# A change to a kernel

A Trainium2 kernel in Tile. Each change is traced through the code before it is run; then its result is given, and at the end why.

## The inputs

From the reference program:

~~~python
kernel_name = 'mk_seq_postln_d2_jaxref_r8_359c28'
~~~

The reference program's inputs, by name, type and shape:

~~~text
L0_attn_x: float32 [4, 512, 256]
L0_attn_Wq: float32 [256, 256]
L0_attn_Wk: float32 [256, 256]
L0_attn_Wv: float32 [256, 256]
L0_attn_Wp: float32 [256, 256]
L0_attn_bp: float32 [256]
L0_ffn_router_w: float32 [256, 8]
L0_ffn_router_b: float32 [8]
L0_ffn_expert_w: float32 [8, 256, 256]
L0_ffn_expert_b: float32 [8, 256]
L0_ffn_out_w: float32 [256, 256]
L0_ffn_out_b: float32 [256]
L1_attn_w_q: float32 [256, 2048]
L1_attn_w_kv: float32 [256, 1024]
L1_attn_w_dense: float32 [2048, 256]
L1_ffn_router_w: float32 [8, 256]
L1_ffn_w1: float32 [1024, 256]
L1_ffn_b1: float32 [1024]
L1_ffn_w2: float32 [256, 1024]
L1_ffn_b2: float32 [256]
~~~

## The kernel

This version passes the check below.

~~~python
from contextlib import ExitStack
import concourse.bass as bass
import concourse.tile as tile
from concourse import mybir
from concourse._compat import with_exitstack
F32 = mybir.dt.float32
F32R = mybir.dt.float32r
BF16 = mybir.dt.bfloat16
U32 = mybir.dt.uint32
AF = mybir.ActivationFunctionType
ALU = mybir.AluOpType
AX = mybir.AxisListType
PSUM = bass.MemoryType.PSUM
DRAM = bass.MemoryType.DRAM
P = 128
NB = 4
T = 512
E = 256
NT = NB * T
NTILE = NT // P
H0 = 16
D0 = 16
NE = 8
H1 = 16
G1 = 4
FF = 1024
CAP = 64
EPS = 1e-5
NEG = -3.0e38
SC0 = 0.25
SC1 = 128.0 ** -0.5
def split(nc, hi, lo, src):
    nc.scalar.copy(hi, src)
    nc.vector.tensor_tensor(lo, src, hi.bitcast(F32), ALU.subtract)
def split_sb(nc, hi, lo, src):
    nc.vector.tensor_copy(hi, src)
    nc.vector.tensor_tensor(lo, src, hi.bitcast(F32), ALU.subtract)
@with_exitstack
def kernel_body(
    ctx: ExitStack,
    tc: tile.TileContext,
    x, xT, wqkvT, wpT, bp,
    rw0, rb0, ew, eb, ow, ob,
    wq, wkv, wd,
    rw1T, w1T, b1c, w2T, b2,
    ident_d, maskT_d, mask1_d, blk_d, sel_d, tri_d, iota_d,
    out,
):
    nc = tc.nc
    PE, ACT, DVE, POOL, SP = nc.tensor, nc.scalar, nc.vector, nc.gpsimd, nc.sync
    cp = ctx.enter_context(tc.tile_pool(name="cp", bufs=1))
    lnp = ctx.enter_context(tc.tile_pool(name="lnp", bufs=2))
    dr = ctx.enter_context(tc.tile_pool(name="dr", bufs=2, space=DRAM))
    ident = cp.tile([P, P], F32, name="ident")
    identb = cp.tile([P, P], BF16, name="identb")
    mask1 = cp.tile([P, 2, P], BF16, name="mask1")
    blk = cp.tile([64, T], BF16, name="blk")
    sel = cp.tile([64, 2, P], BF16, name="sel")
    tri = cp.tile([P, P], BF16, name="tri")
    onesb = cp.tile([P, P], BF16, name="onesb")
    iota = cp.tile([P, NE], F32, name="iota")
    half = cp.tile([P, 4], F32, name="half")
    def consts(st, maskT):
        SP.dma_start(ident, ident_d)
        POOL.memset(half, -0.5)
        DVE.memset(onesb, 1.0)
        DVE.memset(maskT, 0.0)
        m0, m1, tr = st[:, 0:128], st[:, 128:256], st[:, 256:384]
        bk = st[0:64, 384:896]
        se = st[0:64, 896:1152].rearrange("p (a q) -> p a q", a=2)
        SP.dma_start(m0, maskT_d)
        SP.dma_start(m1, mask1_d)
        SP.dma_start(bk, blk_d)
        SP.dma_start(se, sel_d)
        SP.dma_start(tr, tri_d)
        SP.dma_start(iota, iota_d[None, :].to_broadcast([P, NE]))
        POOL.tensor_copy(identb, ident)
        DVE.tensor_copy(maskT[:, 384:512], m0)
        DVE.tensor_copy(mask1[:, 0, :], m1)
        DVE.tensor_copy(mask1[:, 1, :], m1)
        DVE.tensor_copy(blk, bk)
        DVE.tensor_copy(sel, se)
        DVE.tensor_copy(tri, tr)
    X = cp.tile([P, NTILE, E], F32, name="X")
    R = [cp.tile([P, 2, 4, 16], F32, name=f"R{i}") for i in range(2)]
    for r in R:
        DVE.memset(r, NEG)
    def bcast(src, n, pool, name):
        t = pool.tile([P, n], F32, name=name)
        SP.dma_start(t, src[None, :].to_broadcast([P, n]))
        return t
    def layernorm(b, src, dst, tag):
        st = lnp.tile([P, 4, 6], F32, tag="st", name=f"st{tag}{b}")
        mv = lnp.tile([P, 4, 2], F32, tag="mv", name=f"mv{tag}{b}")
        rs = lnp.tile([P, 4], F32, tag="rs", name=f"rs{tag}{b}")
        for t in range(4):
            DVE.bn_stats(st[:, t, :], src[:, t, :])
            DVE.bn_aggr(mv[:, t, :], st[:, t, :])
        POOL.tensor_scalar(rs, mv[:, :, 1], EPS, 0.0, ALU.add, ALU.add)
        POOL.tensor_tensor(rs, rs, half, ALU.pow)
        for t in range(4):
            DVE.tensor_scalar(dst[:, t, :], src[:, t, :], mv[:, t, 0:1], rs[:, t:t + 1],
                              ALU.subtract, ALU.mult)
    def transpose_batch(b, xh, xl, psp, tag):
        for c in range(2):
            ps = psp.tile([P, T], F32, tag=tag, name=f"tp{b}{c}")
            for t in range(4):
                PE.transpose(ps[:, t * P:(t + 1) * P], X[:, 4 * b + t, c * P:(c + 1) * P], ident)
            split(nc, xh[:, c, :], xl[:, c, :], ps)
    def mm3(ps, lh, ll, rh, rl, start, stop):
        PE.matmul(ps, lh, rh, start=start, stop=False)
        PE.matmul(ps, lh, rl, start=False, stop=False)
        PE.matmul(ps, ll, rh, start=False, stop=stop)
    def shift_rows(r, rtp, tag, zp, name):
        r2 = zp.tile([P, 32], F32, tag="r2", name=f"r2{name}")
        DVE.tensor_reduce(r2.rearrange("p (h k) -> p h k", h=2),
                          r.rearrange("p h s k -> p h k s"), AX.X, ALU.max)
        rt = rtp.tile([P, T], F32, tag=tag, name=f"rt{name}")
        PE.transpose(rt[0:32, 0:P], r2, ident)
        mn = zp.tile([32, 32], F32, tag="mn", name=f"mn{name}")
        DVE.tensor_reduce(mn, rt[0:32, 0:P].rearrange("p (q i) -> p i q", i=32), AX.X, ALU.max, negate=True)
        mb = zp.tile([64, 32], BF16, tag="mb", name=f"mb{name}")
        DVE.tensor_copy(mb[0:32, :], mn)
        DVE.tensor_tensor(mb[32:64, :], mn, mb[0:32, :], ALU.subtract)
        z = zp.tile([64, T], BF16, tag="z", name=f"z{name}")
        DVE.tensor_tensor(z.rearrange("p (k i) -> p k i", i=32), blk.rearrange("p (k i) -> p k i", i=32),
                          mb[:, None, :].to_broadcast([64, 16, 32]), ALU.mult)
        return z
    with ExitStack() as s0:
        wp0 = s0.enter_context(tc.tile_pool(name="wp0", bufs=1))
        wph = wp0.tile([P, 2, E], F32R, name="wph")
        wpl = wp0.tile([P, 2, E], F32R, name="wpl")
        zz = wp0.tile([2, P], F32, name="zz")
        DVE.memset(zz, 0.0)
        NBUF = 4
        QS = [wp0.tile([P, 2048], F32R, name=f"QS{i}") for i in range(NBUF)]
        KS = [wp0.tile([P, 2048], F32R, name=f"KS{i}") for i in range(NBUF)]
        QR = wp0.tile([48, H0, P], F32, name="QR")
        KR = wp0.tile([48, H0, P], F32, name="KR")
        Vt = [wp0.tile([P, 64, 32], F32, name=f"Vt{i}") for i in range(2)]
        maskT = wp0.tile([P, T], BF16, name="maskT")
        junk = wp0.tile([P, T], BF16, name="junk")
        a2 = s0.enter_context(tc.tile_pool(name="ap02", bufs=2))
        pp = s0.enter_context(tc.tile_pool(name="pp0", bufs=7))
        psm = s0.enter_context(tc.tile_pool(name="psm0", bufs=2, space=PSUM))
        pss = s0.enter_context(tc.tile_pool(name="pss0", bufs=3, space=PSUM))
        psw = s0.enter_context(tc.tile_pool(name="psw0", bufs=2, space=PSUM))
        psv = s0.enter_context(tc.tile_pool(name="psv0", bufs=1, space=PSUM))
        sa = ExitStack()
        ap = sa.enter_context(tc.tile_pool(name="apA", bufs=1))
        wqh = ap.tile([P, 2, 768], F32R, name="wqh")
        wql = ap.tile([P, 2, 768], F32R, name="wql")
        scrs = {}
        vds = {}
        pts = {}
        rms = {}
        cts = {}
        def load_x(b):
            xt = ap.tile([P, 2, T], F32, tag="xt", name=f"xt{b}", bufs=2)
            SP.dma_start(xt, xT[:, b * T:(b + 1) * T].rearrange("(c p) t -> p c t", p=P))
            return xt
        def stageA(b):
            xt = load_x(b) if b else xt0
            xh = ap.tile([P, 2, T], F32R, tag="xh", name=f"xh{b}")
            xl = ap.tile([P, 2, T], F32R, tag="xl", name=f"xl{b}")
            split(nc, xh, xl, xt)
            yield
            scr = dr.tile([4, 2 * P, T], F32, tag="scr", name=f"scr{b}", bufs=4)
            for wi in range(2):
                for c in range(2):
                    ps = psw.tile([P, T], F32, tag="w", name=f"qk{b}{wi}{c}")
                    col = wi * E + c * P
                    for k in range(2):
                        mm3(ps, wqh[:, k, col:col + P], wql[:, k, col:col + P],
                            xh[:, k, :], xl[:, k, :], k == 0, k == 1)
                    hl = ap.tile([P, 2, T], F32R, tag="hl", name=f"hl{b}{wi}{c}")
                    split(nc, hl[:, 0, :], hl[:, 1, :], ps)
                    SP.dma_start(scr[2 * wi:2 * wi + 2, c * P:(c + 1) * P, :].rearrange("w p t -> p w t"),
                                 hl.bitcast(F32))
                    yield
            scrs[b] = scr
            vs = ap.tile([P, 4, E], F32, tag="vs", name=f"vs{b}")
            for t2 in range(2):
                ps = psw.tile([P, T], F32, tag="w", name=f"v{b}{t2}")
                for tt in range(2):
                    t = 2 * t2 + tt
                    for k in range(2):
                        mm3(ps[:, tt * E:(tt + 1) * E], xh[:, k, t * P:(t + 1) * P], xl[:, k, t * P:(t + 1) * P],
                            wqh[:, k, 2 * E:], wql[:, k, 2 * E:], k == 0, k == 1)
                ACT.copy(vs[:, 2 * t2:2 * t2 + 2, :].rearrange("p t e -> p (t e)"), ps)
                yield
            vds[b] = dr.tile([T, E], F32, tag="vd", name=f"vd{b}", bufs=4)
            SP.dma_start(vds[b].rearrange("(t p) e -> p t e", p=P), vs)
            yield
        def load_v(b):
            SP.dma_start(Vt[b % 2][:, :, 0:D0],
                         vds[b].rearrange("(k r) (c d) -> (r c) k d", r=8, d=D0))
        def load_raw(g):
            scr = scrs[g // 4]
            cols = slice(P * (g % 4), P * (g % 4) + P)
            for dst, ks in ((QR, (0, 1, 0)), (KR, (2, 2, 3))):
                for r, k in enumerate(ks):
                    SP.dma_start(dst[16 * r:16 * r + 16, :, :],
                                 scr[k, :, cols].rearrange("(c d) t -> d c t", d=D0))
        def relay(g):
            q, k = QS[g % NBUF], KS[g % NBUF]
            ACT.copy(k[0:48, :].rearrange("p (t c) -> p t c", c=16), KR.rearrange("p c t -> p t c"))
            POOL.tensor_scalar(q[0:48, :].rearrange("p (t c) -> p c t", c=16), QR, 1.0, 0.0, ALU.mult, ALU.add)
            SP.dma_start(q[64:66, :].bitcast(F32).rearrange("p (a b) -> p a b", b=P),
                         zz[:, None, :].to_broadcast([2, 16, P]))
        def maxpass(n):
            g, i = n // 4, n % 4
            q, k = QS[g % NBUF], KS[g % NBUF]
            if i == 0:
                rms[g] = a2.tile([P, 4, 4], F32, tag="rm", name=f"rm{g}")
            rm = rms[g]
            qb = lambda j: q[:, T * i + P * j:T * i + P * j + P]
            kb = lambda m: k[:, T * i:T * i + m]
            def red(j, src):
                m = P * (j + 1)
                DVE.tensor_tensor_reduce(junk[:, 0:m], src, maskT[:, T - m:T], 1.0, NEG, ALU.add, ALU.max,
                                         rm[:, i, j:j + 1])
            a = psm.tile([P, T], F32, tag="m", name=f"ma{n}")
            PE.matmul(a, qb(3), kb(512), start=True, stop=True)
            red(3, a)
            a = psm.tile([P, T], F32, tag="m", name=f"mb{n}")
            PE.matmul(a[:, 0:384], qb(2), kb(384), start=True, stop=True)
            red(2, a[:, 0:384])
            a = psm.tile([P, T], F32, tag="m", name=f"mc{n}")
            PE.matmul(a[:, 0:256], qb(1), kb(256), start=True, stop=True)
            PE.matmul(a[:, 256:512], qb(0), kb(256), start=True, stop=True)
            red(1, a[:, 0:256])
            red(0, a[:, 256:384])
        def chain(g):
            rt = psw.tile([P, T], F32, tag="w", name=f"rt{g}")
            PE.transpose(rt[0:16, 0:P], rms[g].rearrange("p h k -> p (h k)"), ident)
            hl = a2.tile([16, 2, P], F32R, tag="mhl", name=f"mhl{g}")
            DVE.tensor_scalar(hl[:, 0, :], rt[0:16, 0:P], -1.0, None, ALU.mult)
            DVE.scalar_tensor_tensor(hl[:, 1, :], rt[0:16, 0:P], -1.0, hl[:, 0, :].bitcast(F32),
                                     ALU.mult, ALU.subtract)
            for w in range(2):
                SP.dma_start(QS[g % NBUF][64 + w:65 + w, :].bitcast(F32).rearrange("o (h t) -> o h t", t=P),
                             hl[:, w, :].bitcast(F32))
        def scores0(n):
            g, i = n // 4, n % 4
            q, k = QS[g % NBUF], KS[g % NBUF]
            kk = lambda j: k[:, T * i + P * j:T * i + P * j + P]
            qq = lambda j: q[:, T * i + P * j:T * i + T]
            pt = pp.tile([P, 1280], F32, tag="pt", name=f"pt{n}")
            pts[n] = pt
            A = pss.tile([P, T], F32, tag="s", name=f"A{n}")
            PE.matmul(A, kk(0), qq(0), start=True, stop=False)
            PE.matmul(A[:, 0:P], identb, mask1[:, 0, :], start=False, stop=True)
            ACT.activation(pt[:, 0:512], A, AF.Exp, scale=SC0)
            B = pss.tile([P, T], F32, tag="s", name=f"B{n}")
            PE.matmul(B[:, 0:384], kk(1), qq(1), start=True, stop=False)
            PE.matmul(B[:, 0:P], identb, mask1[:, 0, :], start=False, stop=True)
            ACT.activation(pt[:, 512:896], B[:, 0:384], AF.Exp, scale=SC0)
            C = pss.tile([P, T], F32, tag="s", name=f"C{n}")
            PE.matmul(C[:, 0:256], kk(3), qq(2), start=True, stop=True, skip_group_check=True)
            PE.matmul(C[:, 256:512], kk(2), qq(2), start=False, stop=True, skip_group_check=True)
            PE.matmul(C[:, 128:384], identb, mask1.rearrange("p a q -> p (a q)"), start=False, stop=True,
                      skip_group_check=True)
            ACT.activation(pt[:, 896:1280], C[:, 128:512], AF.Exp, scale=SC0)
        OFF0 = (0, 512, 1024, 896)
        pvs = {}
        def pv0(g, j):
            b, hq = g // 4, g % 4
            if j == 0:
                pvs[g] = psv.tile([P, T], F32, tag="pv", name=f"pv{g}")
            pv = pvs[g]
            n = T - P * j
            for i in range(4):
                PE.matmul(pv[32 * i:32 * i + 32, P * j:T], Vt[b % 2][:, 16 * hq + 4 * i + j, :],
                          pts[4 * g + i][:, OFF0[j]:OFF0[j] + n],
                          start=(j == 0), stop=(j == 3), tile_position=(0, 32 * i))
            if j == 3:
                u = a2.tile([P, T], F32, tag="u", name=f"u{g}")
                ACT.copy(u, pv)
                if hq == 0:
                    cts[b] = (ap.tile([P, 2, T], F32, tag="ct", name=f"ct{b}", bufs=2),
                              dr.tile([H0, T], F32, tag="sd", name=f"sd{b}"))
                ct, sd = cts[b]
                for i in range(4):
                    r = 16 * ((4 * hq + i) % 8)
                    SP.dma_start(ct[r:r + 16, hq // 2, :], u[32 * i:32 * i + 16, :])
                SP.dma_start(sd[4 * hq:4 * hq + 4, :], u[16::32, :])
        ctx_s = {}
        def stageC(b, c):
            ct, sd = cts[b]
            rc = a2.tile([P, 32], F32, tag="rc", name=f"rc{b}{c}")
            SP.dma_start(rc, sd[8 * c:8 * c + 8, :].rearrange("h (a f) -> (h a) f", f=32))
            yield
            yield
            DVE.reciprocal(rc, rc)
            rd = dr.tile([8, T], F32, tag="rd", name=f"rd{b}{c}")
            SP.dma_start(rd.rearrange("h (a f) -> (h a) f", f=32), rc)
            rb = ap.tile([P, T], F32, tag="rb", name=f"rb{b}{c}", bufs=2)
            SP.dma_start(rb, rd[:, None, :].to_broadcast([8, 16, T]))
            yield
            yield
            yield
            if c == 0:
                ctx_s[b] = (ap.tile([P, 2, T], F32R, tag="nh", name=f"nh{b}"),
                            ap.tile([P, 2, T], F32R, tag="nl", name=f"nl{b}"))
            nh, nl = ctx_s[b]
            POOL.tensor_tensor(ct[:, c, :], ct[:, c, :], rb, ALU.mult)
            split(nc, nh[:, c, :], nl[:, c, :], ct[:, c, :])
            yield
            if c == 0:
                return
            for t2 in range(2):
                ps = psw.tile([P, T], F32, tag="w", name=f"wp{b}{t2}")
                for tt in range(2):
                    t = 2 * t2 + tt
                    for k in range(2):
                        mm3(ps[:, tt * E:(tt + 1) * E], nh[:, k, t * P:(t + 1) * P], nl[:, k, t * P:(t + 1) * P],
                            wph[:, k, :], wpl[:, k, :], k == 0, k == 1)
                xs = X[:, 4 * b + 2 * t2:4 * b + 2 * t2 + 2, :].rearrange("p t e -> p (t e)")
                DVE.tensor_tensor(xs, xs, ps, ALU.add)
                yield
            layernorm(b, X[:, 4 * b:4 * b + 4, :], X[:, 4 * b:4 * b + 4, :], "a")
            yield
        fillA, fillC = [], []
        def step(q):
            while q:
                try:
                    next(q[0])
                    return True
                except StopIteration:
                    q.pop(0)
            return False
        NH = NB * H0
        xt0 = load_x(0)
        for c in range(2):
            a = pp.tile([P, 1280], F32, tag="pt", name=f"wa{c}")
            SP.dma_start(a[:, 0:768], wqkvT[c * P:(c + 1) * P, :])
            split(nc, wqh[:, c], wql[:, c], a[:, 0:768])
        a = pp.tile([P, 1280], F32, tag="pt", name="wb")
        SP.dma_start(a[:, 0:512].rearrange("p (c n) -> p c n", c=2), wpT.rearrange("(c p) n -> p c n", p=P))
        wbv = a[:, 0:512].rearrange("p (c n) -> p c n", c=2)
        split(nc, wph, wpl, wbv)
        consts(pp.tile([P, 1280], F32, tag="pt", name="cst"), maskT)
        bpb = bcast(bp, E, wp0, "bpb")
        for i in range(NBUF):
            POOL.memset(QS[i].bitcast(F32), 0.0)
            POOL.memset(KS[i].bitcast(F32), 0.0)
            POOL.memset(KS[i][64:66, :].bitcast(F32), 1.0)
        for v in Vt:
            DVE.memset(v[:, :, D0:], 1.0)
        for _ in stageA(0):
            pass
        fillA = [stageA(1), stageA(2), stageA(3)]
        for n in range(-14, NH + 4):
            if (n + 10) % 4 == 0 and 0 <= n + 10 < NH:
                relay((n + 10) // 4)
            if (n + 14) % 4 == 0 and n + 14 < NH:
                load_raw((n + 14) // 4)
            if n % 16 == 12 or n == -10:
                b = max(0, n // 16 + 1)
                if b < NB:
                    load_v(b)
                    SP.dma_start(X[:, 4 * b:4 * b + 4, :],
                                 x[b * T:(b + 1) * T, :].rearrange("(t p) e -> p t e", p=P))
                    for t in range(4):
                        POOL.tensor_tensor(X[:, 4 * b + t, :], X[:, 4 * b + t, :], bpb, ALU.add)
            if 0 <= n + 6 < NH:
                maxpass(n + 6)
                if (n + 6) % 4 == 3:
                    chain((n + 6) // 4)
            if n >= 4:
                pv0(n // 4 - 1, n % 4)
            if 0 <= n < NH:
                scores0(n)
            if n < 4:
                for _ in range(2):
                    step(fillA)
            if n == 3:
                while step(fillA):
                    pass
                sa.close()
                ap = s0.enter_context(tc.tile_pool(name="apC", bufs=1))
            if n >= 4:
                g = n // 4 - 1
                if n % 4 == 3 and g % 2 == 1:
                    fillC.append(stageC(g // 4, (g % 4) // 2))
            step(fillC)
        while step(fillC):
            pass
    def top2(L, pool, tag):
        mx = pool.tile([P, 4, 8], F32, tag="mx", name=f"mx{tag}")
        ix = pool.tile([P, 4, 8], U32, tag="ix", name=f"ix{tag}")
        for t in range(4):
            DVE.max(mx[:, t, :], L[:, t, :])
            DVE.max_index(ix[:, t, :], mx[:, t, :], L[:, t, :])
        ixf = pool.tile([P, 4, 2], F32, tag="ixf", name=f"ixf{tag}")
        DVE.tensor_copy(ixf, ix[:, :, 0:2])
        oh = pool.tile([P, 2, 4, NE], F32, tag="oh", name=f"oh{tag}")
        for k in range(2):
            DVE.tensor_tensor(oh[:, k], iota[:, None, :].to_broadcast([P, 4, NE]),
                              ixf[:, :, k:k + 1].to_broadcast([P, 4, NE]), ALU.is_equal)
        return mx, oh
    def router(b, xh, xl, rh, rl, psp, tag):
        ps = psp.tile([P, T], F32, tag=tag, name=f"ro{b}")
        for t in range(4):
            for k in range(2):
                mm3(ps[:, t * NE:(t + 1) * NE], xh[:, k, t * P:(t + 1) * P], xl[:, k, t * P:(t + 1) * P],
                    rh[:, k, :], rl[:, k, :], k == 0, k == 1)
        return ps[:, 0:4 * NE].rearrange("p (t e) -> p t e", e=NE)
    with ExitStack() as s1:
        wp1 = s1.enter_context(tc.tile_pool(name="wp1", bufs=1))
        ewh = wp1.tile([P, 2, NE, E], F32R, name="ewh")
        ewl = wp1.tile([P, 2, NE, E], F32R, name="ewl")
        owh = wp1.tile([P, 2, E], F32R, name="owh")
        owl = wp1.tile([P, 2, E], F32R, name="owl")
        rwh = wp1.tile([P, 2, NE], F32R, name="rwh")
        rwl = wp1.tile([P, 2, NE], F32R, name="rwl")
        ebr = wp1.tile([65, NE * E], BF16, name="ebr")
        with tc.tile_pool(name="wst1", bufs=2) as st:
            for c in range(2):
                a = st.tile([P, NE, E], F32, tag="ea", name=f"ea{c}")
                SP.dma_start(a, ew[:, c * P:(c + 1) * P, :].rearrange("e p o -> p e o"))
                split_sb(nc, ewh[:, c], ewl[:, c], a)
            a = st.tile([P, 2, E], F32, tag="oa", name="oa")
            SP.dma_start(a, ow.rearrange("(c p) n -> p c n", p=P))
            split_sb(nc, owh, owl, a)
            a = st.tile([P, 2, NE], F32, tag="ra", name="ra")
            SP.dma_start(a, rw0.rearrange("(c p) n -> p c n", p=P))
            split_sb(nc, rwh, rwl, a)
            a = st.tile([65, NE * E], F32, tag="eb", name="eba", bufs=1)
            for i in range(3):
                SP.dma_start(a[32 * i:32 * i + 1, :], eb.rearrange("e o -> (e o)")[None, :])
            DVE.memset(ebr, 0.0)
            DVE.tensor_copy(ebr[0:1, :], a[0:1, :])
            for i in (1, 2):
                s = slice(32 * i, 32 * i + 1)
                for _ in range(i):
                    DVE.tensor_copy(ebr[s, :], a[s, :])
                    DVE.tensor_tensor(a[s, :], a[s, :], ebr[s, :], ALU.subtract)
                DVE.tensor_copy(ebr[s, :], a[s, :])
        rbb = bcast(rb0, NE, wp1, "rbb")
        obb = bcast(ob, E, wp1, "obb")
        w2 = s1.enter_context(tc.tile_pool(name="wk1", bufs=2))
        psb = s1.enter_context(tc.tile_pool(name="ps1", bufs=4, space=PSUM))
        for b in range(NB):
            xh = w2.tile([P, 2, T], F32R, tag="xh", name=f"fxh{b}")
            xl = w2.tile([P, 2, T], F32R, tag="xl", name=f"fxl{b}")
            transpose_batch(b, xh, xl, psb, "t")
            L = w2.tile([P, 4, NE], F32, tag="L", name=f"L{b}")
            DVE.tensor_tensor(L, router(b, xh, xl, rwh, rwl, psb, "t"),
                              rbb[:, None, :].to_broadcast([P, 4, NE]), ALU.add)
            mx, oh = top2(L, w2, f"f{b}")
            g = w2.tile([P, 2, 4], F32, tag="g", name=f"g{b}")
            DVE.tensor_tensor(g[:, 1], mx[:, :, 1], mx[:, :, 0], ALU.subtract)
            ACT.activation(g[:, 1], g[:, 1], AF.Exp)
            DVE.tensor_scalar(g[:, 0], g[:, 1], 1.0, None, ALU.add)
            DVE.reciprocal(g[:, 0], g[:, 0])
            DVE.tensor_tensor(g[:, 1], g[:, 1], g[:, 0], ALU.mult)
            for k in range(2):
                DVE.tensor_tensor(oh[:, k], oh[:, k], g[:, k, :, None].to_broadcast([P, 4, NE]), ALU.mult)
            gate = w2.tile([P, 4, NE], F32, tag="gate", name=f"gate{b}")
            DVE.tensor_tensor(gate, oh[:, 0], oh[:, 1], ALU.add)
            comb = w2.tile([P, 4, E], F32, tag="comb", name=f"comb{b}")
            for t in range(4):
                POOL.tensor_tensor(X[:, 4 * b + t, :], X[:, 4 * b + t, :], obb, ALU.add)
                for e2 in range(NE // 2):
                    ps = psb.tile([P, T], F32, tag="e", name=f"ex{b}{t}{e2}")
                    es = slice(2 * e2, 2 * e2 + 2)
                    PE.matmul(ps, onesb[0:65, :], ebr[:, e2 * T:(e2 + 1) * T], start=True, stop=False)
                    for k in range(2):
                        mm3(ps, xh[:, k, t * P:(t + 1) * P], xl[:, k, t * P:(t + 1) * P],
                            ewh[:, k, es, :], ewl[:, k, es, :], False, k == 1)
                    ge = w2.tile([P, 2, E], F32, tag="ge", name=f"ge{b}{t}{e2}", bufs=3)
                    ACT.activation(ge.rearrange("p a b -> p (a b)"), ps, AF.Gelu_apprx_tanh)
                    for i in range(2):
                        e = 2 * e2 + i
                        if e == 0:
                            DVE.tensor_scalar(comb[:, t, :], ge[:, i, :], gate[:, t, e:e + 1], None, ALU.mult)
                        else:
                            DVE.scalar_tensor_tensor(comb[:, t, :], ge[:, i, :], gate[:, t, e:e + 1],
                                                     comb[:, t, :], ALU.mult, ALU.add)
            ch = w2.tile([P, 2, T], F32R, tag="ch", name=f"ch{b}")
            cl = w2.tile([P, 2, T], F32R, tag="cl", name=f"cl{b}")
            for c in range(2):
                ps = psb.tile([P, T], F32, tag="t", name=f"ct{b}{c}")
                for t in range(4):
                    PE.transpose(ps[:, t * P:(t + 1) * P], comb[:, t, c * P:(c + 1) * P], ident)
                split(nc, ch[:, c, :], cl[:, c, :], ps)
            for t2 in range(2):
                ps = psb.tile([P, T], F32, tag="e", name=f"oo{b}{t2}")
                for tt in range(2):
                    t = 2 * t2 + tt
                    for k in range(2):
                        mm3(ps[:, tt * E:(tt + 1) * E], ch[:, k, t * P:(t + 1) * P], cl[:, k, t * P:(t + 1) * P],
                            owh[:, k, :], owl[:, k, :], k == 0, k == 1)
                xs = X[:, 4 * b + 2 * t2:4 * b + 2 * t2 + 2, :].rearrange("p t e -> p (t e)")
                DVE.tensor_tensor(xs, xs, ps, ALU.add)
            layernorm(b, X[:, 4 * b:4 * b + 4, :], X[:, 4 * b:4 * b + 4, :], "b")
    with ExitStack() as s2:
        wp2 = s2.enter_context(tc.tile_pool(name="wp2", bufs=1))
        wqh = wp2.tile([P, 2, H1 * P], F32R, name="wq1h")
        wql = wp2.tile([P, 2, H1 * P], F32R, name="wq1l")
        wkh = wp2.tile([P, 2, 2 * G1 * P], F32R, name="wkh")
        wkl = wp2.tile([P, 2, 2 * G1 * P], F32R, name="wkl")
        wdh = wp2.tile([P, H1, E], F32R, name="wdh")
        wdl = wp2.tile([P, H1, E], F32R, name="wdl")
        with tc.tile_pool(name="wst2", bufs=2) as st:
            for c in range(2):
                a = st.tile([P, 2048], F32, tag="a", name=f"qa{c}")
                SP.dma_start(a, wq[c * P:(c + 1) * P, :])
                split_sb(nc, wqh[:, c], wql[:, c], a)
            a = st.tile([P, 2048], F32, tag="a", name="kva")
            av = a.rearrange("p (c n) -> p c n", c=2)
            SP.dma_start(av, wkv.rearrange("(c p) n -> p c n", p=P))
            split_sb(nc, wkh, wkl, av)
            for c in range(2):
                a = st.tile([P, 2048], F32, tag="a", name=f"da{c}")
                av = a.rearrange("p (h n) -> p h n", n=E)
                SP.dma_start(av, wd[c * 1024:(c + 1) * 1024, :].rearrange("(h p) n -> p h n", p=P))
                split_sb(nc, wdh[:, 8 * c:8 * c + 8], wdl[:, 8 * c:8 * c + 8], av)
        ones32 = wp2.tile([P, 32], F32, name="ones32")
        DVE.memset(ones32, 1.0)
        w1 = s2.enter_context(tc.tile_pool(name="w12", bufs=1))
        w2 = s2.enter_context(tc.tile_pool(name="w22", bufs=2))
        zp = s2.enter_context(tc.tile_pool(name="zp2", bufs=2))
        psc = s2.enter_context(tc.tile_pool(name="psc2", bufs=1, space=PSUM))
        psw = s2.enter_context(tc.tile_pool(name="psw2", bufs=3, space=PSUM))
        st = {}
        def proj_batch(b):
            xh = w1.tile([P, 2, T], F32R, tag="xh", name=f"axh{b}")
            xl = w1.tile([P, 2, T], F32R, tag="xl", name=f"axl{b}")
            transpose_batch(b, xh, xl, psw, "w")
            st["x", b] = (xh, xl)
        def proj_v(b, g2):
            xh, xl = st["x", b]
            v = w2.tile([P, 4, 2 * P], F32, tag="v", name=f"v1{b}{g2}")
            c0 = 512 + 2 * P * g2
            for t2 in range(2):
                ps = psw.tile([P, T], F32, tag="w", name=f"vp{b}{g2}{t2}")
                for tt in range(2):
                    t = 2 * t2 + tt
                    for k in range(2):
                        mm3(ps[:, tt * 256:(tt + 1) * 256], xh[:, k, t * P:(t + 1) * P], xl[:, k, t * P:(t + 1) * P],
                            wkh[:, k, c0:c0 + 256], wkl[:, k, c0:c0 + 256], k == 0, k == 1)
                ACT.copy(v[:, 2 * t2:2 * t2 + 2, :].rearrange("p t c -> p (t c)"), ps)
            st["v", b, g2] = v
        def proj_k(b, g):
            xh, xl = st["x", b]
            kh = w2.tile([P, T], F32R, tag="kh", name=f"kh{b}{g}")
            kl = w2.tile([P, T], F32R, tag="kl", name=f"kl{b}{g}")
            ps = psw.tile([P, T], F32, tag="w", name=f"kp{b}{g}")
            for k in range(2):
                mm3(ps, wkh[:, k, g * P:(g + 1) * P], wkl[:, k, g * P:(g + 1) * P],
                    xh[:, k, :], xl[:, k, :], k == 0, k == 1)
            split(nc, kh, kl, ps)
            st["k", b, g] = (kh, kl)
        def proj_q(p):
            b, g, hp = p // 8, (p // 2) % 4, p % 2
            if p % 8 == 0:
                proj_batch(b)
            if p % 4 == 0:
                proj_v(b, g // 2)
            if p % 2 == 0:
                proj_k(b, g)
            xh, xl = st["x", b]
            qh = w2.tile([P, 2, T], F32R, tag="qh", name=f"qh{p}")
            ql = w2.tile([P, 2, T], F32R, tag="ql", name=f"ql{p}")
            for i in range(2):
                h = 4 * g + 2 * hp + i
                ps = psw.tile([P, T], F32, tag="w", name=f"qp{p}{i}")
                for k in range(2):
                    mm3(ps, wqh[:, k, h * P:(h + 1) * P], wql[:, k, h * P:(h + 1) * P],
                        xh[:, k, :], xl[:, k, :], k == 0, k == 1)
                split(nc, qh[:, i, :], ql[:, i, :], ps)
            st["q", p] = (qh, ql)
        def scores1(p, r):
            b, g = p // 8, (p // 2) % 4
            kh, kl = st["k", b, g]
            qh, ql = st["q", p]
            bk = [psc.tile([P, T], F32, tag=f"S{i}", name=f"S{p}{i}") for i in range(5)]
            def s3(o, j, q, start, stop):
                kj = slice(P * j, P * (j + 1))
                PE.matmul(o, kh[:, kj], q(qh), start=start, stop=True, skip_group_check=True)
                PE.matmul(o, kh[:, kj], q(ql), start=False, stop=True, skip_group_check=True)
                PE.matmul(o, kl[:, kj], q(qh), start=False, stop=True, skip_group_check=True)
            def tm(o, i_, n_, last=True):
                PE.matmul(o, identb, mask1 if n_ == 2 else mask1[:, 0, :], start=False, stop=True,
                          skip_group_check=True)
            def red(o, i_):
                DVE.tensor_reduce(o, i_, AX.X, ALU.max, apply_transpose=True)
            for i in range(2):
                s3(bk[i], 0, lambda q: q[:, i, :], True, False)
                tm(bk[i][:, 0:P], 0, 1)
                red(r[:, i, 0, :], bk[i].rearrange("p (k i) -> p k i", i=32))
            s3(bk[2], 1, lambda q: q[:, :, 256:512], True, True)
            red(r[:, :, 1, 8:16], bk[2].rearrange("p (h k i) -> p h k i", h=2, i=32))
            s3(bk[3][:, 0:256], 1, lambda q: q[:, :, 128:256], True, False)
            tm(bk[3][:, 0:256], 0, 2, False)
            s3(bk[3][:, 256:512], 3, lambda q: q[:, :, 384:512], False, False)
            tm(bk[3][:, 256:512], 0, 2)
            red(r[:, :, 2, 4:8], bk[3][:, 0:256].rearrange("p (h k i) -> p h k i", h=2, i=32))
            red(r[:, :, 3, 12:16], bk[3][:, 256:512].rearrange("p (h k i) -> p h k i", h=2, i=32))
            s3(bk[4], 2, lambda q: q[:, :, 256:512], True, False)
            tm(bk[4].rearrange("p (h q) -> p h q", h=2)[:, :, 0:P], 0, 2)
            red(r[:, :, 2, 8:16], bk[4].rearrange("p (h k i) -> p h k i", h=2, i=32))
            return bk
        def exp1(p, bk, z):
            pt = w2.tile([P, 5, T], F32, tag="pt", name=f"p1{p}", bufs=3)
            def sh(o, i, c0, c1):
                PE.matmul(o, sel[:, i, :], z[:, c0:c1], start=False, stop=True, skip_group_check=True)
            for n in range(5):
                for i in range(2):
                    if n < 2:
                        if i == n:
                            sh(bk[n], i, 0, 512)
                    elif n in (2, 4):
                        sh(bk[n][:, 256 * i:256 * i + 256], i, 256, 512)
                    else:
                        sh(bk[n][:, P * i:P * i + P], i, 128, 256)
                        sh(bk[n][:, 256 + P * i:256 + P * i + P], i, 384, 512)
                ACT.activation(pt[:, n, :], bk[n], AF.Exp, scale=SC1)
            return pt
        def chunks(pt, i):
            return [
                (0, 0, 512, pt[:, i, :]),
                (1, 256, 512, pt[:, 2, 256 * i:256 * i + 256]),
                (1, 128, 256, pt[:, 3, P * i:P * i + P]),
                (3, 384, 512, pt[:, 3, 256 + P * i:256 + P * i + P]),
                (2, 256, 512, pt[:, 4, 256 * i:256 * i + 256]),
            ]
        def pv1(p, i):
            b, g = p // 8, (p // 2) % 4
            pt = st["p", p]
            v = st["v", b, g // 2]
            ps = psw.tile([P, T], F32, tag="w", name=f"pv{p}{i}")
            cs = chunks(pt, i)
            for n, (j, c0, c1, src) in enumerate(cs):
                PE.matmul(ps[:, c0:c1], v[:, j, (g % 2) * P:(g % 2 + 1) * P], src, start=(n == 0), stop=(n == 4))
            if (p % 2, i) == (0, 0):
                st["u", p // 2] = w2.tile([P, 4, T], F32, tag="u", name=f"u{p}")
            ACT.copy(st["u", p // 2][:, 2 * (p % 2) + i, :], ps)
        def sums1(gi):
            ps = psw.tile([P, T], F32, tag="w", name=f"sm{gi}")
            cl = [chunks(st["p", 2 * gi + i // 2], i % 2) for i in range(4)]
            for n in range(5):
                for i in range(4):
                    j, c0, c1, src = cl[i][n]
                    PE.matmul(ps[32 * i:32 * i + 32, c0:c1], ones32, src, start=(n == 0), stop=(n == 4),
                              tile_position=(0, 32 * i))
            sb = w1.tile([P, T], F32, tag="sb", name=f"sb{gi}")
            ACT.copy(sb, ps)
            sd = dr.tile([4, T], F32, tag="sd1", name=f"sd1{gi}")
            SP.dma_start(sd, sb[0::32, :])
            rc = zp.tile([P, 16], F32, tag="rc", name=f"rc1{gi}")
            SP.dma_start(rc, sd.rearrange("h (a f) -> (h a) f", f=16))
            st["rc", gi] = rc
        def recip1(gi):
            rc = st["rc", gi]
            DVE.reciprocal(rc, rc)
            rd = dr.tile([4, T], F32, tag="rd1", name=f"rd1{gi}")
            SP.dma_start(rd.rearrange("h (a f) -> (h a) f", f=16), rc)
            rb = w1.tile([P, 4, T], F32R, tag="rb", name=f"rb1{gi}")
            SP.dma_start(rb.bitcast(F32).rearrange("p h t -> p (h t)"),
                         rd.rearrange("h t -> (h t)")[None, :].to_broadcast([P, 4 * T]))
            st["rb", gi] = rb
        def dense1(gi, part):
            b, g = gi // 4, gi % 4
            if part == 0:
                u, rb = st["u", gi], st["rb", gi]
                nh = w1.tile([P, 4, T], F32R, tag="nh", name=f"nh1{gi}")
                nl = rb
                for i in range(4):
                    POOL.tensor_tensor(u[:, i, :], u[:, i, :], rb[:, i, :].bitcast(F32), ALU.mult)
                    split(nc, nh[:, i, :], nl[:, i, :], u[:, i, :])
                st["n", gi] = (nh, nl)
                return
            nh, nl = st["n", gi]
            t2 = part - 1
            ps = psw.tile([P, T], F32, tag="w", name=f"dn{gi}{t2}")
            for tt in range(2):
                t = 2 * t2 + tt
                for i in range(4):
                    mm3(ps[:, tt * E:(tt + 1) * E], nh[:, i, t * P:(t + 1) * P], nl[:, i, t * P:(t + 1) * P],
                        wdh[:, 4 * g + i, :], wdl[:, 4 * g + i, :], i == 0, i == 3)
            xs = X[:, 4 * b + 2 * t2:4 * b + 2 * t2 + 2, :].rearrange("p t e -> p (t e)")
            DVE.tensor_tensor(xs, xs, ps, ALU.add)
            if g == 3 and t2 == 1:
                layernorm(b, X[:, 4 * b:4 * b + 4, :], X[:, 4 * b:4 * b + 4, :], "c")
        NP = 32
        proj_q(0)
        for p in range(NP + 5):
            if p < NP:
                r = R[p % 2]
                bk = scores1(p, r)
            if 1 <= p <= NP:
                pv1(p - 1, 0)
            if p % 2 == 1 and p >= 5 and (p - 5) // 2 < 16:
                dense1((p - 5) // 2, 0)
            if p < NP:
                z = shift_rows(r, psw, "w", zp, f"1{p}")
            if p + 1 < NP:
                proj_q(p + 1)
            if 1 <= p <= NP:
                pv1(p - 1, 1)
                if p % 2 == 0:
                    sums1(p // 2 - 1)
            if p < NP:
                st["p", p] = exp1(p, bk, z)
            if p % 2 == 1 and p >= 3 and (p - 3) // 2 < 16:
                recip1((p - 3) // 2)
            if p % 2 == 1 and p >= 5 and (p - 5) // 2 < 16:
                dense1((p - 5) // 2, 1)
                dense1((p - 5) // 2, 2)
    with ExitStack() as s3:
        wp3 = s3.enter_context(tc.tile_pool(name="wp3", bufs=1))
        w1h = wp3.tile([P, 2, FF], F32R, name="w1h")
        w1l = wp3.tile([P, 2, FF], F32R, name="w1l")
        w2h = wp3.tile([P, 8, E], F32R, name="w2h")
        w2l = wp3.tile([P, 8, E], F32R, name="w2l")
        rwh = wp3.tile([P, 2, NE], F32R, name="rw1h")
        rwl = wp3.tile([P, 2, NE], F32R, name="rw1l")
        with tc.tile_pool(name="wst3", bufs=1) as st3:
            a = st3.tile([P, 2, FF], F32, name="w1a")
            SP.dma_start(a, w1T.rearrange("(c p) n -> p c n", p=P))
            split_sb(nc, w1h, w1l, a)
            a = st3.tile([P, 8, E], F32, name="w2a")
            SP.dma_start(a, w2T.rearrange("(c p) n -> p c n", p=P))
            split_sb(nc, w2h, w2l, a)
            a = st3.tile([P, 2, NE], F32, name="rwa")
            SP.dma_start(a, rw1T.rearrange("(c p) n -> p c n", p=P))
            split_sb(nc, rwh, rwl, a)
        b1s = wp3.tile([P, 8], F32, name="b1s")
        SP.dma_start(b1s, b1c)
        b2b = bcast(b2, E, wp3, "b2b")
        wk = s3.enter_context(tc.tile_pool(name="wk3", bufs=2))
        wk1 = s3.enter_context(tc.tile_pool(name="wk31", bufs=1))
        psb = s3.enter_context(tc.tile_pool(name="ps3", bufs=4, space=PSUM))
        xs = []
        oha = wk1.tile([P, 2, NTILE, NE], F32, name="oha")
        ohb = wk1.tile([P, 2, NTILE, NE], BF16, name="ohb")
        pr = wk1.tile([P, 2, NTILE], F32, name="pr")
        for b in range(NB):
            xh = wk1.tile([P, 2, T], F32R, tag=f"xh{b}", name=f"gxh{b}")
            xl = wk1.tile([P, 2, T], F32R, tag=f"xl{b}", name=f"gxl{b}")
            transpose_batch(b, xh, xl, psb, "t")
            xs.append((xh, xl))
            L = wk.tile([P, 4, NE], F32, tag="L", name=f"L1{b}")
            DVE.tensor_copy(L, router(b, xh, xl, rwh, rwl, psb, "t"))
            mx, oh = top2(L, wk, f"g{b}")
            DVE.tensor_copy(oha[:, :, 4 * b:4 * b + 4, :], oh)
            DVE.tensor_copy(ohb[:, :, 4 * b:4 * b + 4, :], oh)
            DVE.tensor_tensor(L, L, mx[:, :, 0:1].to_broadcast([P, 4, NE]), ALU.subtract)
            ACT.activation(L, L, AF.Exp)
            s = wk.tile([P, 4], F32, tag="s", name=f"s{b}")
            DVE.tensor_reduce(s, L, AX.X, ALU.add)
            DVE.reciprocal(pr[:, 0, 4 * b:4 * b + 4], s)
            DVE.tensor_tensor(mx[:, :, 1], mx[:, :, 1], mx[:, :, 0], ALU.subtract)
            ACT.activation(mx[:, :, 1], mx[:, :, 1], AF.Exp)
            DVE.tensor_tensor(pr[:, 1, 4 * b:4 * b + 4], mx[:, :, 1], pr[:, 0, 4 * b:4 * b + 4], ALU.mult)
        NG = 2 * NTILE
        ohbf = ohb.rearrange("p k t e -> p (k t e)")
        pw = psb.tile([P, T], F32, tag="t", name="pw")
        PE.matmul(pw[:, 0:NG * NE], tri, ohbf, start=True, stop=True)
        pt_ = psb.tile([P, T], F32, tag="t", name="ptot")
        PE.matmul(pt_[:, 0:NG * NE], onesb, ohbf, start=True, stop=True)
        pa = [wk1.tile([P, NG, NE], F32, name=f"pfx{i}") for i in range(2)]
        DVE.memset(pa[0][:, 0, :], 0.0)
        DVE.tensor_copy(pa[0][:, 1:, :], pt_[:, 0:(NG - 1) * NE].rearrange("p (g e) -> p g e", e=NE))
        cur = 0
        sft = 1
        while sft < NG:
            src, dst = pa[cur], pa[1 - cur]
            DVE.tensor_copy(dst[:, 0:sft, :], src[:, 0:sft, :])
            DVE.tensor_tensor(dst[:, sft:, :], src[:, sft:, :], src[:, 0:NG - sft, :], ALU.add)
            cur = 1 - cur
            sft *= 2
        pos = pa[1 - cur]
        DVE.tensor_tensor(pos, pw[:, 0:NG * NE].rearrange("p (g e) -> p g e", e=NE), pa[cur], ALU.add)
        DVE.tensor_scalar(pos, pos, CAP + 0.5, None, ALU.is_lt)
        DVE.tensor_tensor(pos, pos, oha.rearrange("p k t e -> p (k t) e"), ALU.mult)
        kp = wk1.tile([P, 2, NTILE], F32, name="kp")
        DVE.tensor_reduce(kp.rearrange("p k t -> p (k t)"), pos, AX.X, ALU.add)
        DVE.tensor_tensor(kp, kp, pr, ALU.mult)
        wt = wk1.tile([P, NTILE], F32, name="wt")
        DVE.tensor_tensor(wt, kp[:, 0, :], kp[:, 1, :], ALU.add)
        for b in range(NB):
            xh, xl = xs[b]
            gh = wk1.tile([P, 8, T], F32R, tag="gh", name=f"gh{b}")
            gl = wk1.tile([P, 8, T], F32R, tag="gl", name=f"gl{b}")
            for f in range(8):
                ps = psb.tile([P, T], F32, tag="e", name=f"h1{b}{f}")
                for k in range(2):
                    mm3(ps, w1h[:, k, f * P:(f + 1) * P], w1l[:, k, f * P:(f + 1) * P],
                        xh[:, k, :], xl[:, k, :], k == 0, k == 1)
                ge = wk.tile([P, T], F32, tag="ge", name=f"ge1{b}{f}")
                ACT.activation(ge, ps, AF.Gelu, bias=b1s[:, f:f + 1])
                split_sb(nc, gh[:, f, :], gl[:, f, :], ge)
            for t2 in range(2):
                ps = psb.tile([P, T], F32, tag="e", name=f"o1{b}{t2}")
                for tt in range(2):
                    t = 2 * t2 + tt
                    for f in range(8):
                        mm3(ps[:, tt * E:(tt + 1) * E], gh[:, f, t * P:(t + 1) * P], gl[:, f, t * P:(t + 1) * P],
                            w2h[:, f, :], w2l[:, f, :], f == 0, f == 7)
                y = wk.tile([P, 2, E], F32, tag="y", name=f"y{b}{t2}")
                DVE.tensor_tensor(y, ps.rearrange("p (t e) -> p t e", t=2),
                                  b2b[:, None, :].to_broadcast([P, 2, E]), ALU.add)
                for tt in range(2):
                    i = 4 * b + 2 * t2 + tt
                    DVE.scalar_tensor_tensor(X[:, i, :], y[:, tt, :], wt[:, i:i + 1], X[:, i, :],
                                             ALU.mult, ALU.add)
            o = wk.tile([P, 4, E], F32, tag="o", name=f"o{b}")
            layernorm(b, X[:, 4 * b:4 * b + 4, :], o, "d")
            SP.dma_start(out[b * T:(b + 1) * T, :].rearrange("(t p) e -> p t e", p=P), o)
_OUTS = [((2048, 256), 'float32')]
def _layout(i):
    import numpy as np
    g = {k: np.asarray(v) for k, v in i.items()}
    x = g['L0_attn_x'].reshape(2048, 256)
    kk = np.arange(128)
    q = np.arange(128)
    neg = np.float32(-1.0e37)
    mask1 = np.where(kk[:, None] > q[None, :], neg, np.float32(0))
    rows = np.arange(64)
    blk = (rows[:, None] % 16 == np.arange(512)[None, :] // 32).astype(np.float32)
    sel = np.zeros((64, 2, 128), np.float32)
    for r in range(64):
        sel[r, (r % 32) // 16, :] = 1.0
    tri = (kk[:, None] <= q[None, :]).astype(np.float32)
    return [
        x, x.T,
        np.concatenate([g['L0_attn_Wq'].T, g['L0_attn_Wk'].T, g['L0_attn_Wv'].T], axis=1),
        g['L0_attn_Wp'].T, g['L0_attn_bp'],
        g['L0_ffn_router_w'], g['L0_ffn_router_b'], g['L0_ffn_expert_w'], g['L0_ffn_expert_b'],
        g['L0_ffn_out_w'], g['L0_ffn_out_b'],
        g['L1_attn_w_q'], g['L1_attn_w_kv'], g['L1_attn_w_dense'],
        g['L1_ffn_router_w'].T, g['L1_ffn_w1'].T, g['L1_ffn_b1'].reshape(8, 128).T,
        g['L1_ffn_w2'].T, g['L1_ffn_b2'],
        np.eye(128, dtype=np.float32), np.ascontiguousarray(mask1.T).astype(np.float32), mask1.astype(np.float32),
        blk, sel, tri, np.arange(8, dtype=np.float32),
    ]
def kernel(**inputs):
    import numpy as _np
    import concourse.bacc as _bacc
    import concourse.tile as _tile
    from concourse import mybir as _mybir
    from concourse.bass_utils import run_bass_kernel_spmd as _run
    nc = _bacc.Bacc("TRN2", target_bir_lowering=False, num_devices=1)
    arrays, args = {}, []
    for n, a in enumerate(_layout(inputs)):
        a = _np.ascontiguousarray(a)
        arrays[f"in_{n}_dram"] = a
        args.append(nc.dram_tensor(f"in_{n}_dram", a.shape, _mybir.dt.from_np(a.dtype), kind="ExternalInput").ap())
    for i, (shape, dtype) in enumerate(_OUTS):
        dt = _mybir.dt.from_np(_np.dtype(dtype))
        args.append(nc.dram_tensor(f"out_{i}_dram", shape, dt, kind="ExternalOutput").ap())
    with _tile.TileContext(nc) as tc:
        kernel_body(tc, *args)
    r = _run(nc, [arrays], core_ids=[0])
    return r.results[0]["out_0_dram"].reshape(4, 512, 256)
~~~

## The check

Each version is built for the chip and then run in the instruction-level simulator with its race detector on. The run must end, and the outputs must be finite and agree with the reference within bounds. A version can fail by a data race, a semaphore race, a deadlock, NaN or inf, wrong values, a read of memory that it has not written, or a refusal by the build. The simulator fills memory that was never written with NaN and refuses most reads of bytes that still belong to an earlier tile. Tile gives a tile its slot at its first write; tiles of one tag take their slots in the order in which the code first writes them, while other ready work may be reordered; a deadlock over slots is found when the kernel is built.

## Change 1, to the kernel above

~~~diff
--- before.py
+++ after.py
@@ -854,7 +854,7 @@
     for i, (shape, dtype) in enumerate(_OUTS):
         dt = _mybir.dt.from_np(_np.dtype(dtype))
         args.append(nc.dram_tensor(f"out_{i}_dram", shape, dt, kind="ExternalOutput").ap())
-    with _tile.TileContext(nc) as tc:
+    with _tile.TileContext(nc, linearize=True) as tc:
         kernel_body(tc, *args)
     r = _run(nc, [arrays], core_ids=[0])
     return r.results[0]["out_0_dram"].reshape(4, 512, 256)
~~~

### Trace

1. The diff has one hunk. `_tile.TileContext(nc)` becomes `_tile.TileContext(nc, linearize=True)`. No tile, tag, shape, index, bank or engine call in `kernel_body` changes. What it touches is the order in which traced instructions may be issued, across every pool. By its name, the flag keeps them in the written order; its implementation is not printed.

2. What must hold under written order: when the code first writes a tile of a tag, fewer than `bufs` earlier tiles of that tag may still have an accessor further down the text. Without the flag, a first write short of a slot can be passed by other ready work. So each rotating tag is walked in text order.

3. Phase 0, tag `pt`, `bufs=7`. `scores0(n)` writes pt n, and `pv0(g, j)` reads pts 4g..4g+3 at n = 4g+4..4g+7. First trip: at n=6, pts 0..6 are live, which is seven. At n=7, `pv0(0,3)` stands before `scores0(7)`, so four are freed first. The last trips, n=64..67, add no pt. It fits exactly.

4. Phase 0 PSUM. Could `psw` (2) be held across a yield? `qk`, `v`, `rt` and `wp` tiles are each drained by `split`, `ACT.copy` or DVE before the next yield. `psm`, `pss` and `psv` tiles are drained in `red`, by `Exp`, and at `if j == 3: ... ACT.copy(u, pv)` before the next g. None is outstanding.

5. Phase 0 generators. `QR`/`KR`: `relay(g)` at n=4g-10 precedes `load_raw(g+1)` in the same iteration. `ct` has 2 buffers: ct(b) starts at n=16b+7 and is finished near 16b+25, while ct(b+2) starts at 16b+39. `fillC` runs one generator at a time, so `nh`, `nl`, `rb` and `rc` do not overlap beyond their counts. `sa.close()` at n=3 follows the drained `fillA`.

6. Phase 1: `psb` has tags `t` and `e` with four slots each, and every tile is consumed right after its matmuls. `ge`, `comb`, `ch` and `L` are consumed within their b.

7. Phase 2, the skewed pipeline. `S0..S4` are written in `scores1(p)` and drained by `exp1(p)` in the same iteration. `kh`, `qh`, `v` have 2: kh(m+1) is written in iteration 2m+1, after the last read of kh(m) by `scores1(2m+1)`; kh(m) is the older of two anyway. `pt` (3) is freed by `sums1` before `exp1` of the same even iteration.

8. Tag `u`, `w2` with `bufs=2`. It is written first in `pv1(p, 0)` with p even: `st["u", p // 2] = w2.tile([P, 4, T], F32, tag="u", ...)`, then `ACT.copy(st["u", p // 2][...], ps)`. Calls `pv1(p - 1, 0)` give u for group 0 in iteration 1, group 1 in iteration 3, group 2 in iteration 5. Who frees group 0? `dense1((p - 5) // 2, 0)`, which multiplies `u[:, i, :]` and splits it, first at p=5.

9. Order inside iteration 5: `pv1(4, 0)` stands above `dense1(0, 0)`. The copy into the third u needs group 0's slot; group 1's readers are in iteration 7. Group 0's slot is freed only by instructions that come later in the text. Under a fixed order the copy cannot be placed until `dense1(0, 0)` has been, and that cannot be placed until the copy has been. This is a cycle. The unflagged build escapes because `dense1(0, 0)` depends only on group 0's u and rb and may go ahead.

10. Tag `rb` in `w1`, `bufs=1`. At p=5 the text has `recip1(1)`, which DMAs into rb for group 1, before `dense1(0, 1)` and `dense1(0, 2)`. Those read `nl = rb` of group 0. The single slot is still needed: a second cycle of the same kind, met later in the text.

11. Phase 3 tags: `gh`, `gl`, `ge`, `y`, `o` are each consumed within their b before the next write; nothing is found there.

12. Forecast: no access changes value, so wrong data is not expected. The first obstacle is the third `u` in iteration 5, then `rb`. Both are certain in text order, and a slot deadlock appears at build. The residual doubt is whether the flag truly fixes the text order.

Verdict before the run: it deadlocks (chance of passing: 5 in 100).

### Result

The version deadlocked.

~~~text
DeadlockException: Deadlock detected!
Tile u4_5169 (needed by I-5170, InstTensorCopy from kernel.py::641) is waiting for a slot of tag 'u' of pool 'w22' (bufs=2); all of that tag's slots are held by u0_4677, u2_4906.
If the tiles on a line above must be live at the same time, raise bufs= for their tag or give some of them another tag.
  line 857, in kernel: with _tile.TileContext(nc, linearize=True) as tc:
~~~

## Trying a fix

Step 9 found this: `u4_5169` is the third `u`, created by `pv1(4, 0)`, and `u0_4677`, `u2_4906` hold both slots of `w22`. Part 0 of `dense1` must come first in the text. Step 10's `rb` slip needs `recip1` after the last `dense1` part.

~~~diff
--- before.py
+++ after.py
@@ -693,8 +693,8 @@
                 r = R[p % 2]
                 bk = scores1(p, r)
+            if p % 2 == 1 and p >= 5 and (p - 5) // 2 < 16:
+                dense1((p - 5) // 2, 0)
             if 1 <= p <= NP:
                 pv1(p - 1, 0)
-            if p % 2 == 1 and p >= 5 and (p - 5) // 2 < 16:
-                dense1((p - 5) // 2, 0)
             if p < NP:
                 z = shift_rows(r, psw, "w", zp, f"1{p}")
@@ -707,9 +707,9 @@
             if p < NP:
                 st["p", p] = exp1(p, bk, z)
-            if p % 2 == 1 and p >= 3 and (p - 3) // 2 < 16:
-                recip1((p - 3) // 2)
             if p % 2 == 1 and p >= 5 and (p - 5) // 2 < 16:
                 dense1((p - 5) // 2, 1)
                 dense1((p - 5) // 2, 2)
+            if p % 2 == 1 and p >= 3 and (p - 3) // 2 < 16:
+                recip1((p - 3) // 2)
     with ExitStack() as s3:
         wp3 = s3.enter_context(tc.tile_pool(name="wp3", bufs=1))
~~~

In iteration 5 group 0's last `u` read now precedes the third `u`, and its `nl = rb` reads precede group 1's `rb` write. `rb` for group 0 still comes from iteration 3, and each `rc` is read before the next `sums1`. No buffer or byte is added. The remaining risk is a later slot cycle in phase 3 or an effect of the flag itself; the walk of those tags found none. Chance of passing: 88 in 100.

The patched version passed the check.

The run confirms that the build no longer deadlocks and that the outputs agree; the patched version was not run on a chip. The patch cures the fault for the check and keeps `linearize=True`. The hunk for `rb` was not run alone, so its need is unproven. Given up are `pv1(p - 1, 0)` written ahead of part 0 of `dense1`, and `recip1` written ahead of its parts 1 and 2. More `bufs` for `u` and `rb` is another place, its space uncounted.

## Why change 1 failed

The rule comes from the check's text and the message: a first write waits for a free slot of its tag. In a fixed order, a release that stands below that write cannot free it. Before the change, the scheduler could place `dense1(0, 0)` ahead of the blocked copy, since that call needs only group 0's `u` and `rb`.

On a chip. The build stops while the instructions are being ordered, so no program exists and nothing reaches a chip.

The trace in hindsight. Step 9 decided it and holds. Steps 1, 2 and 9 rested on a guess about the flag, whose implementation is not printed; the deadlock and the pass after reordering fit that guess.

Step 10's second cycle recounts correctly, but no run showed it: the first build stopped earlier, and the patched version removed both orders at once.

To carry over. When a change to the Tile context pins instructions to the written order, walk each rotating tag in text order and check that the last use of a slot's old tile stands above the first write of the tile that reuses it, above all in a software-pipelined loop whose consumers are written below the producers.
